# A change to a kernel

A Trainium2 kernel in Tile. Each change is traced through the code before it is run; then its result is given, and at the end why.

## The inputs

The reference program's inputs, by name, type and shape:

~~~text
L0_attn_x: float32 [16, 512, 128]
L0_attn_Wq: float32 [128, 128]
L0_attn_Wk: float32 [128, 32]
L0_attn_Wv: float32 [128, 32]
L0_attn_Wo: float32 [128, 128]
L0_ffn_Win: float32 [128, 64]
L0_ffn_bin_: float32 [64]
L0_ffn_W1: float32 [64, 16]
L0_ffn_b1: float32 [64, 16]
L0_ffn_W2: float32 [64, 16]
L0_ffn_b2: float32 [64]
L0_ffn_Wout: float32 [64, 128]
L0_ffn_bout: float32 [128]
L1_attn_W_toP: float32 [128, 64]
L1_attn_W_U: float32 [128, 64, 4]
L1_attn_W_F: float32 [128, 64]
L1_attn_W_V: float32 [64, 4]
L1_attn_W_lam: float32 [64, 64]
L1_attn_B_mat: float32 [64, 64]
L1_attn_C_mat: float32 [64, 64]
L1_attn_W_fromP: float32 [64, 128]
L1_ffn_gate_w: float32 [8, 128]
L1_ffn_w1: float32 [8, 128, 512]
L1_ffn_w2: float32 [8, 512, 128]
~~~

## The kernel

This version passes the check below.

~~~python
from contextlib import ExitStack
import concourse.bass as bass
import concourse.tile as tile
from concourse import mybir
from concourse.masks import make_causal_mask, make_identity
from concourse._compat import with_exitstack
F32 = mybir.dt.float32
U32 = mybir.dt.uint32
BF16 = mybir.dt.bfloat16
AF = mybir.ActivationFunctionType
ALU = mybir.AluOpType
AX = mybir.AxisListType
P = 128
S = 512
NT = S // P
D = 128
M = 64
HALF = 8
HD = 8
NR = 4
NG = 4
NH = NR * NG
NQP = 10
MXR = 96
E = 8
F = 512
NF = F // P
CAP = 128
EPS = 1e-5
NEG = -1.0e30
@with_exitstack
def tile_macaron(
    ctx: ExitStack,
    tc: tile.TileContext,
    x_in, wq_in, wk_in, wv_in, wo_in,
    win_in, bin_in, kw1_in, kb1_in, kw2_in, kb2_in, wout_in, bout_in,
    wtop_in, wu_in, wf_in, wvv_in, wlam_in, bmat_in, cmat_in, wfrom_in,
    gate_in, mw1_in, mw2_in,
    rope_in, rows_in,
    out,
):
    nc = tc.nc
    B = x_in.shape[0]
    PSUM = bass.MemoryType.PSUM
    const = ctx.enter_context(tc.tile_pool(name="const", bufs=1))
    x = []
    for b in range(B):
        xt = const.tile([P, NT, D], F32, name=f"x{b}")
        nc.sync.dma_start(out=xt, in_=x_in[b].rearrange("(c p) d -> p c d", p=P))
        x.append(xt)
    xnd = [tc.dram_tile([S, D], F32, name=f"xnd{b}") for b in range(B)]
    ident = const.tile([P, P], F32, name="ident")
    make_identity(nc, ident)
    mhalf = const.tile([P, NT], F32, name="mhalf")
    nc.gpsimd.memset(mhalf, -0.5)
    gate_sb = const.tile([E, D], F32, name="gate_sb")
    nc.scalar.dma_start(out=gate_sb, in_=gate_in)
    gateT = const.tile([D, E], F32, name="gateT")
    scores = const.tile([P, NT, B, E], F32, name="scores")
    probs = const.tile([P, NT, B * E], F32, name="probs")
    tokT = const.tile([CAP, B * E], F32, name="tokT")
    tokI = const.tile([CAP, B * E], U32, name="tokI")
    gainT = const.tile([CAP, B * E], F32, name="gainT")
    def layernorm(small, xt, dst):
        st = small.tile([P, NT, 6], F32, name="ln_st")
        mv = small.tile([P, NT, 2], F32, name="ln_mv")
        for c in range(NT):
            nc.vector.bn_stats(out=st[:, c, :], in_=xt[:, c, :])
        for c in range(NT):
            nc.vector.bn_aggr(out=mv[:, c, :], in_=st[:, c, :])
        ve = small.tile([P, NT], F32, name="ln_ve")
        nc.vector.tensor_scalar_add(ve, mv[:, :, 1], EPS)
        rstd = small.tile([P, NT], F32, name="ln_rstd")
        nc.gpsimd.tensor_tensor(rstd, ve, mhalf, ALU.pow)
        for c in range(NT):
            nc.vector.tensor_scalar(
                dst[:, c, :], xt[:, c, :], mv[:, c, 0:1], rstd[:, c : c + 1],
                ALU.subtract, ALU.mult,
            )
    def transposed(psum, tag, src, dst, copy):
        ps = psum.tile([P, NT, P], F32, name="ps_t", tag=tag)
        for c in range(NT):
            nc.tensor.transpose(ps[:, c, :], src[:, c, :], ident)
        copy(dst, ps.rearrange("p c q -> p (c q)"))
    def gate_scores(psum, tag, xnT, b):
        ps = psum.tile([P, NT, E], F32, name="ps_g", tag=tag)
        for c in range(NT):
            nc.tensor.matmul(ps[:, c, :], lhsT=xnT[:, bass.ts(c, P)], rhs=gateT, start=True, stop=True)
        nc.vector.tensor_copy(scores[:, :, b, :], ps)
    with ExitStack() as ph:
        cst = ph.enter_context(tc.tile_pool(name="p1_const", bufs=1))
        small = ph.enter_context(tc.tile_pool(name="p1_small", bufs=4))
        w2p = ph.enter_context(tc.tile_pool(name="p1_w2", bufs=2))
        w1p = ph.enter_context(tc.tile_pool(name="p1_w1", bufs=1))
        vap = ph.enter_context(tc.tile_pool(name="p1_va", bufs=3))
        hp = ph.enter_context(tc.tile_pool(name="p1_h", bufs=4))
        ptp = ph.enter_context(tc.tile_pool(name="p1_pt", bufs=2))
        mm = ph.enter_context(tc.tile_pool(name="p1_mm", bufs=2, space=PSUM))
        avp = ph.enter_context(tc.tile_pool(name="p1_av", bufs=1, space=PSUM))
        kap = ph.enter_context(tc.tile_pool(name="p1_ka", bufs=1, space=PSUM))
        scp = ph.enter_context(tc.tile_pool(name="p1_sc", bufs=2, space=PSUM))
        stp = ph.enter_context(tc.tile_pool(name="p1_st", bufs=2, space=PSUM))
        win = cst.tile([D, 2, M], F32, name="win")
        binc = cst.tile([P, 1], F32, name="binc")
        kw1 = cst.tile([P, HALF], F32, name="kw1")
        kb1 = cst.tile([P, HALF], F32, name="kb1")
        kw2 = cst.tile([P, HALF], F32, name="kw2")
        for a in range(2):
            rows = slice(a * M, (a + 1) * M)
            cols = slice(a * HALF, (a + 1) * HALF)
            nc.scalar.dma_start(out=win[:, a, :], in_=win_in)
            nc.scalar.dma_start(out=binc[rows, :], in_=bin_in.unsqueeze(1))
            nc.scalar.dma_start(out=kw1[rows, :], in_=kw1_in[:, cols])
            nc.scalar.dma_start(out=kb1[rows, :], in_=kb1_in[:, cols])
            nc.scalar.dma_start(out=kw2[rows, :], in_=kw2_in[:, cols])
        kb2 = cst.tile([M, 1], F32, name="kb2")
        nc.scalar.dma_start(out=kb2, in_=kb2_in.unsqueeze(1))
        wout = cst.tile([P, D], F32, name="wout")
        for a in range(2):
            nc.scalar.dma_start(out=wout[a * M : (a + 1) * M, :], in_=wout_in)
        bout = cst.tile([1, D], F32, name="bout")
        nc.scalar.dma_start(out=bout, in_=bout_in.unsqueeze(0))
        rbias = cst.tile([P, HALF], F32, name="rbias")
        nc.vector.scalar_tensor_tensor(rbias, in0=kw1, scalar=binc, in1=kb1, op0=ALU.mult, op1=ALU.add)
        w2w = cst.tile([P, HALF, D], F32, name="w2w")
        for u in range(HALF):
            nc.vector.tensor_scalar(w2w[:, u, :], wout, kw2[:, u : u + 1], 0.5, ALU.mult, ALU.mult)
        ones = cst.tile([1, P], F32, name="ones1")
        nc.gpsimd.memset(ones, 1.0)
        kcr = cst.tile([1, D], F32, name="kcr")
        kcst = cst.tile([P, NT, D], F32, name="kcst")
        KR = NR * HD
        wq = cst.tile([D, NH, HD], F32, name="wq")
        nc.scalar.dma_start(out=wq, in_=wq_in.rearrange("k (h d) -> k h d", d=HD))
        wk = cst.tile([D, 2, NR, HD], F32, name="wk")
        nc.scalar.dma_start(out=wk[:, 0, :, :], in_=wk_in.rearrange("k (h d) -> k h d", d=HD))
        wv = cst.tile([D, KR], F32, name="wv")
        nc.scalar.dma_start(out=wv, in_=wv_in)
        wo = cst.tile([D, D], F32, name="wo")
        nc.scalar.dma_start(out=wo, in_=wo_in)
        rope = cst.tile([P, 2, S], F32, name="rope")
        nc.scalar.dma_start(out=rope, in_=rope_in)
        hh = HD // 2
        wqr = cst.tile([D, NH, HD], F32, name="wqr")
        nc.vector.tensor_copy(wqr[:, :, 0:hh], wq[:, :, hh:HD])
        nc.vector.tensor_copy(wqr[:, :, hh:HD], wq[:, :, 0:hh])
        nc.vector.tensor_copy(wk[:, 1, :, 0:hh], wk[:, 0, :, hh:HD])
        nc.vector.tensor_copy(wk[:, 1, :, hh:HD], wk[:, 0, :, 0:hh])
        identb = cst.tile([P, P], BF16, name="identb")
        make_identity(nc, identb)
        causal = cst.tile([P, P], BF16, name="causal")
        make_causal_mask(nc, causal, NEG)
        QP, KP = [], []
        for i in range(NQP):
            t = cst.tile([P, NG, S], BF16, name=f"qp{i}")
            nc.gpsimd.memset(t[MXR - 32 : MXR, :, :], 0.0)
            QP.append(t)
        for i in range(3):
            t = cst.tile([P, NR, S], BF16, name=f"kp{i}")
            nc.vector.memset(t[MXR - 32 : MXR, :, :], 0.0)
            nc.vector.memset(t[MXR : MXR + 3, :, :], 1.0)
            KP.append(t)
        ROWS = slice(0, MXR + 3)
        def packed(b):
            return [QP[(NR * b + r) % NQP] for r in range(NR)], KP[b % 3]
        psg = mm.tile([D, E], F32, name="ps_gate", tag="mm")
        nc.tensor.transpose(psg, gate_sb, ident[0:E, 0:E])
        nc.vector.tensor_copy(gateT, psg)
        psc = mm.tile([1, D], F32, name="ps_kc", tag="mm")
        nc.tensor.matmul(psc, lhsT=kb2, rhs=wout[0:M, :], start=True, stop=True)
        nc.vector.tensor_add(kcr, psc, bout)
        psc = mm.tile([P, D], F32, name="ps_kc2", tag="mm")
        nc.tensor.matmul(psc, lhsT=ones, rhs=kcr, start=True, stop=True)
        for c in range(NT):
            nc.vector.tensor_scalar_mul(kcst[:, c, :], psc, 0.5)
        def norm(xt):
            st = small.tile([P, NT, 6], F32, name="ln_st")
            mv = small.tile([P, NT, 2], F32, name="ln_mv")
            for c in range(NT):
                nc.vector.bn_stats(out=st[:, c, :], in_=xt[:, c, :])
            yield
            for c in range(NT):
                nc.vector.bn_aggr(out=mv[:, c, :], in_=st[:, c, :])
            rstd = small.tile([P, NT], F32, name="ln_rstd")
            nc.vector.tensor_scalar_add(rstd, mv[:, :, 1], EPS)
            nc.gpsimd.tensor_tensor(rstd, rstd, mhalf, ALU.pow)
            yield
            yield
            xl = w2p.tile([P, NT, D], F32, name="kan_x")
            for c in range(NT):
                nc.vector.tensor_scalar(xl[:, c, :], xt[:, c, :], mv[:, c, 0:1], rstd[:, c : c + 1],
                                        ALU.subtract, ALU.mult)
            yield
            yield
            xT = yield from turned(xl, "kan_xT", w2p)
            return xl, xT
        def turned(src, name, pool):
            ps = mm.tile([P, NT, P], F32, name="ps_t", tag="mm")
            for c in range(NT):
                nc.tensor.transpose(ps[:, c, :], src[:, c, :], ident)
            yield
            dst = pool.tile([P, S], F32, name=name)
            nc.scalar.copy(dst, ps.rearrange("p c q -> p (c q)"))
            yield
            return dst
        def kan(b):
            _, xT = yield from norm(x[b])
            nc.gpsimd.tensor_tensor(x[b], x[b], kcst, ALU.add)
            ps = mm.tile([P, S], F32, name="ps_s", tag="mm")
            nc.tensor.matmul(ps, lhsT=win.rearrange("d a m -> d (a m)"), rhs=xT, start=True, stop=True)
            yield
            sk = w2p.tile([P, S], F32, name="kan_s")
            nc.scalar.copy(sk, ps)
            yield
            po = kap.tile([P, NT, D], F32, name="ps_ko")
            for u in range(HALF):
                h = hp.tile([P, S], F32, name="kan_h")
                nc.scalar.activation(h, sk, AF.Relu, bias=rbias[:, u : u + 1], scale=kw1[:, u : u + 1])
                yield
                for c in range(NT):
                    nc.tensor.matmul(po[:, c, :], lhsT=h[:, bass.ts(c, P)], rhs=w2w[:, u, :],
                                     start=(u == 0 and c == 0), stop=(u == HALF - 1), skip_group_check=True)
                yield
            nc.vector.tensor_add(x[b], po, x[b])
            yield
        def parts(src, r, dst, copies):
            copies(dst[:, 0, :], src)
            yield
            nc.gpsimd.tensor_tensor(r, src, dst[:, 0, :], ALU.subtract)
            yield
            copies(dst[:, 1, :], r)
            yield
            nc.gpsimd.tensor_tensor(dst[:, 2, :], r, dst[:, 1, :], ALU.subtract)
            yield
        def pack(to, scr, rows, first):
            for i in range(3):
                for j in range(3):
                    w = scr[i if first else j][rows]
                    k = (i * 3 + j) * HD
                    nc.sync.dma_start(out=to[k : k + HD, :, :], in_=w.rearrange("(h d) t -> d h t", d=HD))
        def attn_in(b, st):
            _, xT = yield from norm(x[b])
            pk = mm.tile([2 * KR, S], F32, name="ps_pk", tag="mm")
            nc.tensor.matmul(pk, lhsT=wk.rearrange("k w h d -> k (w h d)"), rhs=xT, start=True, stop=True)
            yield
            ka = w1p.tile([KR, S], F32, name="rope_ka")
            nc.vector.tensor_mul(ka, pk[0:KR, :], rope[0:KR, 0, :])
            kb = w1p.tile([KR, S], F32, name="rope_kb")
            nc.vector.tensor_mul(kb, pk[KR : 2 * KR, :], rope[KR : 2 * KR, 1, :])
            pa = mm.tile([P, S], F32, name="ps_pa", tag="mm")
            nc.tensor.matmul(pa, lhsT=wq.rearrange("k h d -> k (h d)"), rhs=xT, start=True, stop=True)
            yield
            k = w1p.tile([KR, S], F32, name="k")
            nc.gpsimd.tensor_tensor(k, ka, kb, ALU.add)
            ta = w1p.tile([P, S], F32, name="rope_a")
            nc.vector.tensor_mul(ta, pa, rope[:, 0, :])
            pb = mm.tile([P, S], F32, name="ps_pb", tag="mm")
            nc.tensor.matmul(pb, lhsT=wqr.rearrange("k h d -> k (h d)"), rhs=xT, start=True, stop=True)
            yield
            tb = w1p.tile([P, S], F32, name="rope_b")
            nc.vector.tensor_mul(tb, pb, rope[:, 1, :])
            pv = mm.tile([P, NT, KR], F32, name="ps_v", tag="mm")
            for c in range(NT):
                nc.tensor.matmul(pv[:, c, :], lhsT=xT[:, bass.ts(c, P)], rhs=wv, start=True, stop=True)
            yield
            q = w1p.tile([P, S], F32, name="q")
            nc.gpsimd.tensor_tensor(q, ta, tb, ALU.add)
            kpart = w1p.tile([KR, 3, S], BF16, name="kpart")
            kp_steps = parts(k, ka, kpart, nc.gpsimd.tensor_copy)
            step(kp_steps)
            va = vap.tile([P, NT, NR, 32], F32, name="va")
            nc.gpsimd.memset(va[:, :, :, HD:32], 0.0)
            nc.gpsimd.memset(va[:, :, :, HD : HD + 1], 1.0)
            nc.vector.tensor_copy(va[:, :, :, 0:HD], pv.rearrange("p c (r d) -> p c r d", d=HD))
            st["va"] = va
            yield
            qpart = w1p.tile([P, 3, S], BF16, name="qpart")
            qp_steps = parts(q, ta, qpart, nc.scalar.copy)
            while step(qp_steps):
                step(kp_steps)
                yield
            run(kp_steps)
            qp, kp = packed(b)
            scr = tc.dram_tile([3, KR, S], BF16, name=f"ks{b}")
            nc.sync.dma_start(out=scr.rearrange("i p t -> p i t"), in_=kpart)
            pack(kp, scr, slice(0, KR), False)
            scr = tc.dram_tile([3, P, S], BF16, name=f"qs{b}")
            nc.sync.dma_start(out=scr.rearrange("i p t -> p i t"), in_=qpart)
            for r in range(NR):
                while taken[0] < NR * b + r - NQP + 1:
                    yield
                pack(qp[r], scr, slice(32 * r, 32 * r + 32), True)
            yield
        def stage_in(b, st):
            yield from kan(b)
            yield from attn_in(b, st)
        BANKS = [(3, (0,)), (3, (1,)), (3, (2,)), (3, (3,)), (2, (0,)), (2, (1,)), (2, (2,)), (2, (3,)),
                 (1, (0, 1)), (1, (2, 3)), (0, (0, 1, 2, 3))]
        def in_bank(ps, gs):
            return ps.rearrange("p (u w) -> p u w", w=S // len(gs))
        def maxima(b, st):
            qp, kp = packed(b)
            for half in range(2):
                mneg = w2p.tile([P, NT, NH // 2], F32, name="mneg")
                for r in (2 * half, 2 * half + 1):
                    for c, gs in BANKS:
                        n = (c + 1) * P
                        v = in_bank(scp.tile([P, S], F32, name="ps_sc"), gs)
                        nc.tensor.matmul(v[:, :, n - P : n], lhsT=identb,
                                         rhs=causal.unsqueeze(1).to_broadcast([P, len(gs), P]),
                                         start=True, stop=False, skip_group_check=True)
                        for u, g in enumerate(gs):
                            nc.tensor.matmul(v[:, u, 0:n], lhsT=qp[r][0 : 9 * HD, g, bass.ts(c, P)],
                                             rhs=kp[0 : 9 * HD, r, 0:n],
                                             start=False, stop=(u == len(gs) - 1), skip_group_check=True)
                        h = (r % 2) * NG + gs[0]
                        nc.vector.tensor_reduce(mneg[:, c, h : h + len(gs)], v[:, :, 0:n], AX.X, ALU.max, negate=True)
                        yield
                max_rows(b, half, mneg)
        def max_rows(b, half, mneg):
            H2 = NH // 2
            ms = w2p.tile([P, NT, 3, H2], BF16, name="ms")
            r = w2p.tile([P, NT, H2], F32, name="ms_r")
            nc.vector.tensor_copy(ms[:, :, 0, :], mneg)
            nc.vector.tensor_sub(r, mneg, ms[:, :, 0, :])
            nc.vector.tensor_copy(ms[:, :, 1, :], r)
            nc.vector.tensor_sub(ms[:, :, 2, :], r, ms[:, :, 1, :])
            pm = mm.tile([3 * H2, NT, P], BF16, name="ps_m", tag="mm")
            for c in range(NT):
                nc.tensor.transpose(pm[:, c, :], ms[:, c, :, :].rearrange("p i h -> p (i h)"), identb)
            mr = w2p.tile([3 * H2, S], BF16, name="mr")
            nc.vector.tensor_copy(mr, pm.rearrange("p c q -> p (c q)"))
            scr = tc.dram_tile([3, H2, S], BF16, name=f"ms{b}_{half}")
            nc.sync.dma_start(out=scr.rearrange("i h t -> (i h) t"), in_=mr)
            for k in range(2):
                nc.sync.dma_start(out=packed(b)[0][2 * half + k][MXR : MXR + 3, :, :],
                                  in_=scr[:, k * NG : (k + 1) * NG, :])
        OFF = [0, 512, 896, 1152]
        def weights(b, st):
            qp, kp = packed(b)
            st["pt"] = {}
            for r in range(NR):
                pt = ptp.tile([P, NG, 1280], F32, name="pt")
                st["pt"][r] = pt
                for c, gs in BANKS:
                    c = NT - 1 - c
                    n = S - c * P
                    v = in_bank(stp.tile([P, S], F32, name="ps_st"), gs)
                    for u, g in enumerate(gs):
                        nc.tensor.matmul(v[:, u, 0:n], lhsT=kp[ROWS, r, bass.ts(c, P)],
                                         rhs=qp[r][ROWS, g, c * P : S], start=True, stop=True)
                    o = pt[:, gs[0] : gs[0] + len(gs), OFF[c] : OFF[c] + n]
                    nc.scalar.activation(o, v[:, :, 0:n], AF.Exp, scale=HD ** -0.5)
                    dg = o[:, :, 0:P]
                    nc.gpsimd.affine_select(out=dg, in_=dg, compare_op=ALU.is_ge, fill=0.0, base=0,
                                            pattern=[[0, len(gs)], [1, P]], channel_multiplier=-1)
                    if c == NT - 1:
                        taken[0] = NR * b + r + 1
                    yield
        def outputs(b, st, r):
            pt, va, y = st["pt"].pop(r), st["va"], st["y"]
            yield
            yield
            po = avp.tile([P, S], F32, name="ps_av")
            for c in range(NT):
                n = S - c * P
                for g in range(NG):
                    nc.tensor.matmul(po[32 * g : 32 * g + 32, c * P : S], lhsT=va[:, c, r, :],
                                     rhs=pt[:, g, OFF[c] : OFF[c] + n], start=(c == 0), stop=(c == NT - 1))
                yield
            oT = w2p.tile([P, NT, P], F32, name="oT")
            nc.scalar.copy(oT.rearrange("p c q -> p (c q)"), po)
            yield
            pq = mm.tile([P, NT, NG, 32], F32, name="ps_oq", tag="mm")
            for c in range(NT):
                nc.tensor.transpose(pq[:, c, :, :].rearrange("p r w -> p (r w)"), oT[:, c, :], ident)
            yield
            rd = small.tile([P, NT, NG, 1], F32, name="rden")
            nc.vector.reciprocal(rd, pq[:, :, :, HD : HD + 1])
            nc.vector.tensor_mul(y[:, :, r, :, :], pq[:, :, :, 0:HD], rd.to_broadcast([P, NT, NG, HD]))
            yield
        def stage_out(b, st):
            yT = yield from turned(st["y"].rearrange("p c r g d -> p c (r g d)"), "yT", w1p)
            po = mm.tile([P, NT, D], F32, name="ps_o", tag="mm")
            for c in range(NT):
                nc.tensor.matmul(po[:, c, :], lhsT=yT[:, bass.ts(c, P)], rhs=wo, start=True, stop=True)
            yield
            nc.vector.tensor_add(x[b], po, x[b])
            yield
            yield from kan(b)
            xn, xT = yield from norm(x[b])
            nc.sync.dma_start(out=xnd[b].rearrange("(c p) d -> p c d", p=P), in_=xn)
            ps = mm.tile([P, NT, E], F32, name="ps_g", tag="mm")
            for c in range(NT):
                nc.tensor.matmul(ps[:, c, :], lhsT=xT[:, bass.ts(c, P)], rhs=gateT, start=True, stop=True)
            yield
            nc.vector.tensor_copy(scores[:, :, b, :], ps)
            yield
        def step(g):
            return g is not None and next(g, g) is not g
        def run(g):
            while step(g):
                pass
        ph.enter_context(tc.manual_schedule(engines={
            mybir.EngineType.PE, mybir.EngineType.Activation, mybir.EngineType.DVE, mybir.EngineType.Pool}))
        taken = [0]
        sts = [dict() for _ in range(B)]
        run(stage_in(0, sts[0]))
        run(maxima(0, sts[0]))
        run(stage_in(1, sts[1]))
        sides = []
        def turn():
            sides[:] = [g for g in sides if step(g)]
        for b in range(B):
            sts[b]["y"] = w2p.tile([P, NT, NR, NG, HD], F32, name="y")
            wts = weights(b, sts[b])
            mxs = maxima(b + 1, sts[b + 1]) if b + 1 < B else None
            if b + 2 < B:
                sides.append(stage_in(b + 2, sts[b + 2]))
                into = sides[-1]
            for i in range(NR * len(BANKS)):
                step(wts)
                step(mxs)
                if i % len(BANKS) == 0 and i:
                    sides.append(outputs(b, sts[b], i // len(BANKS) - 1))
                if i == 13 and b > 0:
                    sides.append(stage_out(b - 1, sts[b - 1]))
                turn()
            run(mxs)
            sides.append(outputs(b, sts[b], NR - 1))
            while b + 2 < B and into in sides:
                turn()
        while sides:
            turn()
        sides.append(stage_out(B - 1, sts[B - 1]))
        while sides:
            turn()
    wexp = ctx.enter_context(tc.tile_pool(name="wexp", bufs=1))
    mw1 = wexp.tile([D, E, F], F32, name="mw1")
    mw2 = wexp.tile([P, E, NF, D], F32, name="mw2")
    for e in range(E):
        nc.scalar.dma_start(out=mw1[:, e, :], in_=mw1_in[e])
        nc.sync.dma_start(out=mw2[:, e, :, :], in_=mw2_in[e].rearrange("(c p) d -> p c d", p=P))
    def experts(last):
        with ExitStack() as ph:
            cst = ph.enter_context(tc.tile_pool(name="moe_const", bufs=1))
            gp = ph.enter_context(tc.tile_pool(name="moe_g", bufs=3))
            wp = ph.enter_context(tc.tile_pool(name="moe_w", bufs=2))
            hp = ph.enter_context(tc.tile_pool(name="moe_h", bufs=3))
            mm = ph.enter_context(tc.tile_pool(name="moe_mm", bufs=2, space=PSUM))
            php = ph.enter_context(tc.tile_pool(name="moe_ph", bufs=2, space=PSUM))
            pyp = ph.enter_context(tc.tile_pool(name="moe_py", bufs=2, space=PSUM))
            pacc = ph.enter_context(tc.tile_pool(name="moe_acc", bufs=2, space=PSUM))
            iota = cst.tile([P, S], F32, name="iota")
            nc.gpsimd.iota(iota, pattern=[[1, S]], base=0, channel_multiplier=0,
                           allow_small_or_imprecise_dtypes=True)
            mx = cst.tile([P, NT * B], F32, name="mx")
            sc3 = scores.rearrange("p c b e -> p (c b) e")
            pr3 = probs.rearrange("p c (b e) -> p (c b) e", e=E)
            nc.vector.tensor_reduce(mx, sc3, AX.X, ALU.max)
            nc.vector.tensor_sub(pr3, sc3, mx.unsqueeze(2).to_broadcast([P, NT * B, E]))
            nc.scalar.activation(pr3, pr3, AF.Exp)
            sm = cst.tile([P, NT * B], F32, name="sm")
            nc.vector.tensor_reduce(sm, pr3, AX.X, ALU.add)
            rs = cst.tile([P, NT * B], F32, name="rs")
            nc.vector.reciprocal(rs, sm)
            nc.vector.tensor_mul(pr3, pr3, rs.unsqueeze(2).to_broadcast([P, NT * B, E]))
            wk = cst.tile([P, S], F32, name="wk")
            transposed(mm, "mm", probs, wk, nc.vector.tensor_copy)
            gain = cst.tile([P, CAP], F32, name="gain")
            tok = cst.tile([P, CAP], U32, name="tok")
            for i in range(CAP // 8):
                m8 = gain[:, bass.ts(i, 8)]
                nc.vector.max(out=m8, in_=wk)
                nc.vector.max_index(tok[:, bass.ts(i, 8)], m8, wk)
                nc.vector.match_replace(out=wk, in_to_replace=m8, in_values=wk, imm_value=-1.0)
            tokf = cst.tile([P, CAP], F32, name="tokf")
            nc.vector.tensor_copy(tokf, tok)
            ps = mm.tile([P, 2, P], F32, name="ps_r", tag="mm")
            nc.tensor.transpose(ps[:, 0, :], tokf, ident)
            nc.tensor.transpose(ps[:, 1, :], gain, ident)
            nc.vector.tensor_copy(tokT, ps[:, 0, :])
            nc.vector.tensor_copy(tokI, ps[:, 0, :])
            nc.vector.tensor_scalar_mul(gainT, ps[:, 1, :], 0.5)
            def fetch(b):
                xg = gp.tile([CAP, E, D], F32, name="xg")
                for e in range(E):
                    n = b * E + e
                    nc.gpsimd.indirect_dma_start(
                        out=xg[:, e, :], out_offset=None, in_=xnd[b],
                        in_offset=bass.IndirectOffsetOnAxis(ap=tokI[:, n : n + 1], axis=0),
                    )
                return xg
            def dispatch(b, xg):
                xinT = wp.tile([D, E, CAP], F32, name="xinT")
                for half in range(2):
                    copy = nc.vector.tensor_copy if half else nc.scalar.copy
                    sl = slice(half * 4, half * 4 + 4)
                    transposed(mm, "mm", xg[:, sl, :], xinT[:, sl, :].rearrange("d e j -> d (e j)"), copy)
                return xinT
            def mlp(b, xinT):
                acc = pacc.tile([P, NT, D], F32, name="acc")
                hs, ys = {}, {}
                for step in range(E + 2):
                    if step < E:
                        e = step
                        pst = php.tile([P, NF, CAP], F32, name="ps_h")
                        for f in range(NF):
                            nc.tensor.matmul(pst[:, f, :], lhsT=mw1[:, e, bass.ts(f, P)],
                                             rhs=xinT[:, e, :], start=True, stop=True)
                        h = hp.tile([P, NF, CAP], F32, name="h")
                        nc.scalar.activation(h, pst, AF.Gelu)
                        hs[e] = h
                    if 1 <= step <= E:
                        e = step - 1
                        n = b * E + e
                        sel = hp.tile([CAP, S], F32, name="sel")
                        nc.vector.tensor_scalar(sel, iota, tokT[:, n : n + 1], None, ALU.is_equal)
                        h = hs.pop(e)
                        py = pyp.tile([CAP, D], F32, name="ps_y")
                        for f in range(NF):
                            nc.tensor.matmul(py, lhsT=h[:, f, :], rhs=mw2[:, e, f, :],
                                             start=(f == 0), stop=(f == NF - 1))
                        ye = hp.tile([CAP, D], F32, name="ye")
                        nc.vector.tensor_scalar_mul(ye, py, gainT[:, n : n + 1])
                        ys[e] = ye, sel
                    if step >= 2:
                        e = step - 2
                        ye, sel = ys.pop(e)
                        for c in range(NT):
                            nc.tensor.matmul(acc[:, c, :], lhsT=sel[:, bass.ts(c, P)], rhs=ye,
                                             start=(e == 0 and c == 0), stop=(e == E - 1),
                                             skip_group_check=True)
                nc.vector.tensor_add(x[b], acc, x[b])
                if last:
                    nc.sync.dma_start(out=out[b].rearrange("(c p) d -> p c d", p=P), in_=x[b])
            xgs = [fetch(0), fetch(1)]
            ready = dispatch(0, xgs.pop(0))
            for b in range(B):
                now = ready
                if b + 2 < B:
                    xgs.append(fetch(b + 2))
                if b + 1 < B:
                    ready = dispatch(b + 1, xgs.pop(0))
                mlp(b, now)
    experts(last=False)
    with ExitStack() as ph:
        cst = ph.enter_context(tc.tile_pool(name="ssm_const", bufs=1))
        small = ph.enter_context(tc.tile_pool(name="ssm_small", bufs=4))
        wp = ph.enter_context(tc.tile_pool(name="ssm_w", bufs=3))
        mm = ph.enter_context(tc.tile_pool(name="ssm_mm", bufs=8, space=PSUM))
        wu = cst.tile([D, M, 4], F32, name="wu")
        nc.scalar.dma_start(out=wu, in_=wu_in)
        wvb = cst.tile([D, M, 4], F32, name="wvb")
        nc.sync.dma_start(out=wvb.rearrange("p m a -> p (m a)"),
                          in_=wvv_in.rearrange("m a -> (m a)").partition_broadcast(P))
        weff = cst.tile([D, M], F32, name="weff")
        nc.scalar.dma_start(out=weff, in_=wtop_in)
        wf = cst.tile([D, M], F32, name="wf")
        nc.scalar.dma_start(out=wf, in_=wf_in)
        blocks = []
        for name, src in (("wlam", wlam_in), ("bmat", bmat_in), ("cmat", cmat_in)):
            t = cst.tile([P, P], F32, name=name)
            nc.gpsimd.memset(t, 0.0)
            for a in range(2):
                nc.sync.dma_start(out=t[a * M : (a + 1) * M, a * M : (a + 1) * M], in_=src)
            blocks.append(t)
        wlam, bmat, cmat = blocks
        wfrom = cst.tile([P, D], F32, name="wfrom")
        for a in range(2):
            nc.scalar.dma_start(out=wfrom[a * M : (a + 1) * M, :], in_=wfrom_in)
        nc.vector.tensor_mul(wu, wu, wvb)
        ws = cst.tile([D, M], F32, name="ws")
        nc.vector.tensor_reduce(ws, wu, AX.X, ALU.add)
        nc.vector.tensor_add(weff, weff, ws)
        for pair in range(B // 2):
            pt = mm.tile([P, S], F32, name="ps_t2", tag="mm")
            pf = mm.tile([P, S], F32, name="ps_f", tag="mm")
            for a in range(2):
                b = 2 * pair + a
                xl = wp.tile([P, NT, D], F32, name="xl")
                layernorm(small, x[b], xl)
                xT = wp.tile([D, S], F32, name="xT")
                transposed(mm, "mm", xl, xT, nc.scalar.copy)
                rows = slice(a * M, (a + 1) * M)
                nc.tensor.matmul(pt[rows, :], lhsT=weff, rhs=xT, start=True, stop=True)
                nc.tensor.matmul(pf[rows, :], lhsT=wf, rhs=xT, start=True, stop=True)
            t = wp.tile([P, S], F32, name="t")
            nc.vector.tensor_copy(t, pt)
            fg = wp.tile([P, S], F32, name="fg")
            nc.scalar.activation(fg, pf, AF.Sigmoid)
            pl = mm.tile([P, S], F32, name="ps_l", tag="mm")
            nc.tensor.matmul(pl, lhsT=wlam, rhs=fg, start=True, stop=True)
            lam = wp.tile([P, S], F32, name="lam")
            nc.scalar.activation(lam, pl, AF.Sigmoid)
            pu = mm.tile([P, S], F32, name="ps_u", tag="mm")
            nc.tensor.matmul(pu, lhsT=bmat, rhs=t, start=True, stop=True)
            s = wp.tile([P, S], F32, name="s")
            nc.vector.tensor_tensor_scan(s, lam, pu, 0.0, ALU.mult, ALU.add)
            pc = mm.tile([P, S], F32, name="ps_c2", tag="mm")
            nc.tensor.matmul(pc, lhsT=cmat, rhs=s, start=True, stop=True)
            tt = wp.tile([P, S], F32, name="tt")
            nc.vector.tensor_add(tt, pc, t)
            for a in range(2):
                b = 2 * pair + a
                rows = slice(a * M, (a + 1) * M)
                po = mm.tile([P, NT, D], F32, name="ps_h2", tag="mm")
                for c in range(NT):
                    nc.tensor.matmul(po[:, c, :], lhsT=tt[rows, bass.ts(c, P)], rhs=wfrom[rows, :],
                                     start=True, stop=True)
                nc.vector.tensor_add(x[b], po, x[b])
                xn = wp.tile([P, NT, D], F32, name="xl")
                layernorm(small, x[b], xn)
                nc.sync.dma_start(out=xnd[b].rearrange("(c p) d -> p c d", p=P), in_=xn)
                xT = wp.tile([D, S], F32, name="xT")
                transposed(mm, "mm", xn, xT, nc.scalar.copy)
                gate_scores(mm, "mm", xT, b)
    experts(last=True)
_INS = [
    "L0_attn_x", "L0_attn_Wq", "L0_attn_Wk", "L0_attn_Wv", "L0_attn_Wo",
    "L0_ffn_Win", "L0_ffn_bin_", "L0_ffn_W1", "L0_ffn_b1", "L0_ffn_W2", "L0_ffn_b2",
    "L0_ffn_Wout", "L0_ffn_bout",
    "L1_attn_W_toP", "L1_attn_W_U", "L1_attn_W_F", "L1_attn_W_V", "L1_attn_W_lam",
    "L1_attn_B_mat", "L1_attn_C_mat", "L1_attn_W_fromP",
    "L1_ffn_gate_w", "L1_ffn_w1", "L1_ffn_w2",
]
_OUTS = [((16, 512, 128), "float32")]
def _constants():
    import numpy as np
    f = np.float32
    half = HD // 2
    inv = (f(1.0) / np.power(f(10000.0), np.arange(half, dtype=f) / f(half))).astype(f)
    fr = (np.arange(S, dtype=f)[None, :] * inv[:, None]).astype(f)
    cos, sin = np.cos(fr).astype(f), np.sin(fr).astype(f)
    d = np.arange(P) % HD
    rope = np.stack([cos[d % half], np.where((d < half)[:, None], -sin[d % half], sin[d % half])], axis=1)
    w = np.arange(P) % 32
    rows = np.stack(
        [w // 8 == g for g in range(NG)] + [w < 16, w == 16, w >= 16, w == 0], axis=1
    )
    return {"rope": np.ascontiguousarray(rope, dtype=f), "rows": np.ascontiguousarray(rows.astype(f))}
def kernel(**inputs):
    import numpy as _np
    import concourse.bacc as _bacc
    import concourse.tile as _tile
    from concourse import mybir as _mybir
    from concourse.bass_utils import run_bass_kernel_spmd as _run
    nc = _bacc.Bacc("TRN2", target_bir_lowering=False, num_devices=1)
    given = {name: _np.ascontiguousarray(inputs[name]) for name in _INS}
    given.update(_constants())
    arrays, args = {}, []
    for name, a in given.items():
        arrays[f"in_{name}_dram"] = a
        args.append(nc.dram_tensor(f"in_{name}_dram", a.shape, _mybir.dt.from_np(a.dtype), kind="ExternalInput").ap())
    for i, (shape, dtype) in enumerate(_OUTS):
        dt = _mybir.dt.from_np(_np.dtype(dtype))
        args.append(nc.dram_tensor(f"out_{i}_dram", shape, dt, kind="ExternalOutput").ap())
    with _tile.TileContext(nc) as tc:
        tile_macaron(tc, *args)
    r = _run(nc, [arrays], core_ids=[0])
    got = tuple(r.results[0][f"out_{i}_dram"] for i in range(len(_OUTS)))
    return got[0]
~~~

## The check

Each version is built for the chip and then run in the instruction-level simulator with its race detector on. The run must end, and the outputs must be finite and agree with the reference within bounds. A version can fail by a data race, a semaphore race, a deadlock, NaN or inf, wrong values, a read of memory that it has not written, or a refusal by the build. The simulator fills memory that was never written with NaN and refuses most reads of bytes that still belong to an earlier tile. Tile gives a tile its slot at its first write; tiles of one tag take their slots in the order in which the code first writes them, while other ready work may be reordered; a deadlock over slots is found when the kernel is built. The race detector takes semaphore waits and drains, with what follows from them, as order. Queue order serves between TensorE's matmuls and transposes, except in the row-tile case below; on another engine it does not order a compute instruction's write after an earlier compute instruction's read, whatever the distance. It also counts as data races, when nothing orders them, two engines on one PSUM bank and 32-partition quadrant, reads included; two matmuls from different row tiles of one tiling mode into one bank and quadrant; and two Pool instructions in which different Q7 cores both read or both write the same 16 partitions, the cores being counted from each operand's start partition. A wait on an engine's compute instruction covers its earlier compute instructions. Most reads of SBUF or PSUM bytes last written under another tensor's name are refused, padding included.

## Change 1, to the kernel above

~~~diff
--- before.py
+++ after.py
@@ -46,8 +46,10 @@
     x = []
     for b in range(B):
         xt = const.tile([P, NT, D], F32, name=f"x{b}")
-        nc.sync.dma_start(out=xt, in_=x_in[b].rearrange("(c p) d -> p c d", p=P))
         x.append(xt)
+    def load(b):
+        nc.sync.dma_start(out=x[b], in_=x_in[b].rearrange("(c p) d -> p c d", p=P))
+    load(0)
     xnd = [tc.dram_tile([S, D], F32, name=f"xnd{b}") for b in range(B)]
     ident = const.tile([P, P], F32, name="ident")
     make_identity(nc, ident)
@@ -93,7 +95,7 @@
         w2p = ph.enter_context(tc.tile_pool(name="p1_w2", bufs=2))
         w1p = ph.enter_context(tc.tile_pool(name="p1_w1", bufs=1))
         vap = ph.enter_context(tc.tile_pool(name="p1_va", bufs=3))
-        hp = ph.enter_context(tc.tile_pool(name="p1_h", bufs=4))
+        hp = ph.enter_context(tc.tile_pool(name="p1_h", bufs=5))
         ptp = ph.enter_context(tc.tile_pool(name="p1_pt", bufs=2))
         mm = ph.enter_context(tc.tile_pool(name="p1_mm", bufs=2, space=PSUM))
         avp = ph.enter_context(tc.tile_pool(name="p1_av", bufs=1, space=PSUM))
@@ -121,58 +123,47 @@
         bout = cst.tile([1, D], F32, name="bout")
         nc.scalar.dma_start(out=bout, in_=bout_in.unsqueeze(0))
         rbias = cst.tile([P, HALF], F32, name="rbias")
-        nc.vector.scalar_tensor_tensor(rbias, in0=kw1, scalar=binc, in1=kb1, op0=ALU.mult, op1=ALU.add)
         w2w = cst.tile([P, HALF, D], F32, name="w2w")
-        for u in range(HALF):
-            nc.vector.tensor_scalar(w2w[:, u, :], wout, kw2[:, u : u + 1], 0.5, ALU.mult, ALU.mult)
         ones = cst.tile([1, P], F32, name="ones1")
-        nc.gpsimd.memset(ones, 1.0)
         kcr = cst.tile([1, D], F32, name="kcr")
         kcst = cst.tile([P, NT, D], F32, name="kcst")
         KR = NR * HD
         wq = cst.tile([D, NH, HD], F32, name="wq")
-        nc.scalar.dma_start(out=wq, in_=wq_in.rearrange("k (h d) -> k h d", d=HD))
+        nc.sync.dma_start(out=wq, in_=wq_in.rearrange("k (h d) -> k h d", d=HD))
         wk = cst.tile([D, 2, NR, HD], F32, name="wk")
-        nc.scalar.dma_start(out=wk[:, 0, :, :], in_=wk_in.rearrange("k (h d) -> k h d", d=HD))
+        nc.sync.dma_start(out=wk[:, 0, :, :], in_=wk_in.rearrange("k (h d) -> k h d", d=HD))
         wv = cst.tile([D, KR], F32, name="wv")
-        nc.scalar.dma_start(out=wv, in_=wv_in)
+        nc.sync.dma_start(out=wv, in_=wv_in)
         wo = cst.tile([D, D], F32, name="wo")
-        nc.scalar.dma_start(out=wo, in_=wo_in)
+        nc.sync.dma_start(out=wo, in_=wo_in)
         rope = cst.tile([P, 2, S], F32, name="rope")
-        nc.scalar.dma_start(out=rope, in_=rope_in)
+        nc.sync.dma_start(out=rope, in_=rope_in)
+        for b in range(1, B):
+            load(b)
         hh = HD // 2
         wqr = cst.tile([D, NH, HD], F32, name="wqr")
-        nc.vector.tensor_copy(wqr[:, :, 0:hh], wq[:, :, hh:HD])
-        nc.vector.tensor_copy(wqr[:, :, hh:HD], wq[:, :, 0:hh])
-        nc.vector.tensor_copy(wk[:, 1, :, 0:hh], wk[:, 0, :, hh:HD])
-        nc.vector.tensor_copy(wk[:, 1, :, hh:HD], wk[:, 0, :, 0:hh])
         identb = cst.tile([P, P], BF16, name="identb")
-        make_identity(nc, identb)
         causal = cst.tile([P, P], BF16, name="causal")
-        make_causal_mask(nc, causal, NEG)
-        QP, KP = [], []
-        for i in range(NQP):
-            t = cst.tile([P, NG, S], BF16, name=f"qp{i}")
-            nc.gpsimd.memset(t[MXR - 32 : MXR, :, :], 0.0)
-            QP.append(t)
-        for i in range(3):
-            t = cst.tile([P, NR, S], BF16, name=f"kp{i}")
-            nc.vector.memset(t[MXR - 32 : MXR, :, :], 0.0)
-            nc.vector.memset(t[MXR : MXR + 3, :, :], 1.0)
-            KP.append(t)
+        QP = [cst.tile([P, NG, S], BF16, name=f"qp{i}") for i in range(NQP)]
+        KP = [cst.tile([P, NR, S], BF16, name=f"kp{i}") for i in range(3)]
         ROWS = slice(0, MXR + 3)
         def packed(b):
             return [QP[(NR * b + r) % NQP] for r in range(NR)], KP[b % 3]
-        psg = mm.tile([D, E], F32, name="ps_gate", tag="mm")
-        nc.tensor.transpose(psg, gate_sb, ident[0:E, 0:E])
-        nc.vector.tensor_copy(gateT, psg)
-        psc = mm.tile([1, D], F32, name="ps_kc", tag="mm")
-        nc.tensor.matmul(psc, lhsT=kb2, rhs=wout[0:M, :], start=True, stop=True)
-        nc.vector.tensor_add(kcr, psc, bout)
-        psc = mm.tile([P, D], F32, name="ps_kc2", tag="mm")
-        nc.tensor.matmul(psc, lhsT=ones, rhs=kcr, start=True, stop=True)
-        for c in range(NT):
-            nc.vector.tensor_scalar_mul(kcst[:, c, :], psc, 0.5)
+        ph.enter_context(tc.manual_schedule(engines={
+            mybir.EngineType.PE, mybir.EngineType.Activation, mybir.EngineType.DVE, mybir.EngineType.Pool}))
+        def step(g):
+            return g is not None and next(g, g) is not g
+        def run(g):
+            while step(g):
+                pass
+        held = [0]
+        def bank(shape, dtype, name):
+            while held[0] == 2:
+                yield
+            held[0] += 1
+            return mm.tile(shape, dtype, name=name, tag="mm")
+        def freed():
+            held[0] -= 1
         def norm(xt):
             st = small.tile([P, NT, 6], F32, name="ln_st")
             mv = small.tile([P, NT, 2], F32, name="ln_mv")
@@ -195,31 +186,38 @@
             xT = yield from turned(xl, "kan_xT", w2p)
             return xl, xT
         def turned(src, name, pool):
-            ps = mm.tile([P, NT, P], F32, name="ps_t", tag="mm")
+            ps = yield from bank([P, NT, P], F32, "ps_t")
             for c in range(NT):
                 nc.tensor.transpose(ps[:, c, :], src[:, c, :], ident)
             yield
             dst = pool.tile([P, S], F32, name=name)
             nc.scalar.copy(dst, ps.rearrange("p c q -> p (c q)"))
+            freed()
             yield
             return dst
         def kan(b):
             _, xT = yield from norm(x[b])
             nc.gpsimd.tensor_tensor(x[b], x[b], kcst, ALU.add)
-            ps = mm.tile([P, S], F32, name="ps_s", tag="mm")
+            ps = yield from bank([P, S], F32, "ps_s")
             nc.tensor.matmul(ps, lhsT=win.rearrange("d a m -> d (a m)"), rhs=xT, start=True, stop=True)
             yield
             sk = w2p.tile([P, S], F32, name="kan_s")
             nc.scalar.copy(sk, ps)
+            freed()
             yield
             po = kap.tile([P, NT, D], F32, name="ps_ko")
-            for u in range(HALF):
-                h = hp.tile([P, S], F32, name="kan_h")
-                nc.scalar.activation(h, sk, AF.Relu, bias=rbias[:, u : u + 1], scale=kw1[:, u : u + 1])
+            hs = []
+            for t in range(HALF + 1):
+                if t < HALF:
+                    h = hp.tile([P, S], F32, name="kan_h")
+                    nc.scalar.activation(h, sk, AF.Relu, bias=rbias[:, t : t + 1], scale=kw1[:, t : t + 1])
+                    hs.append(h)
+                if t > 0:
+                    u = t - 1
+                    for c in range(NT):
+                        nc.tensor.matmul(po[:, c, :], lhsT=hs[u][:, bass.ts(c, P)], rhs=w2w[:, u, :],
+                                         start=(u == 0 and c == 0), stop=(u == HALF - 1), skip_group_check=True)
                 yield
-                for c in range(NT):
-                    nc.tensor.matmul(po[:, c, :], lhsT=h[:, bass.ts(c, P)], rhs=w2w[:, u, :],
-                                     start=(u == 0 and c == 0), stop=(u == HALF - 1), skip_group_check=True)
                 yield
             nc.vector.tensor_add(x[b], po, x[b])
             yield
@@ -240,26 +238,29 @@
                     nc.sync.dma_start(out=to[k : k + HD, :, :], in_=w.rearrange("(h d) t -> d h t", d=HD))
         def attn_in(b, st):
             _, xT = yield from norm(x[b])
-            pk = mm.tile([2 * KR, S], F32, name="ps_pk", tag="mm")
+            pk = yield from bank([2 * KR, S], F32, "ps_pk")
             nc.tensor.matmul(pk, lhsT=wk.rearrange("k w h d -> k (w h d)"), rhs=xT, start=True, stop=True)
             yield
             ka = w1p.tile([KR, S], F32, name="rope_ka")
             nc.vector.tensor_mul(ka, pk[0:KR, :], rope[0:KR, 0, :])
             kb = w1p.tile([KR, S], F32, name="rope_kb")
             nc.vector.tensor_mul(kb, pk[KR : 2 * KR, :], rope[KR : 2 * KR, 1, :])
-            pa = mm.tile([P, S], F32, name="ps_pa", tag="mm")
+            freed()
+            pa = yield from bank([P, S], F32, "ps_pa")
             nc.tensor.matmul(pa, lhsT=wq.rearrange("k h d -> k (h d)"), rhs=xT, start=True, stop=True)
             yield
             k = w1p.tile([KR, S], F32, name="k")
             nc.gpsimd.tensor_tensor(k, ka, kb, ALU.add)
             ta = w1p.tile([P, S], F32, name="rope_a")
             nc.vector.tensor_mul(ta, pa, rope[:, 0, :])
-            pb = mm.tile([P, S], F32, name="ps_pb", tag="mm")
+            freed()
+            pb = yield from bank([P, S], F32, "ps_pb")
             nc.tensor.matmul(pb, lhsT=wqr.rearrange("k h d -> k (h d)"), rhs=xT, start=True, stop=True)
             yield
             tb = w1p.tile([P, S], F32, name="rope_b")
             nc.vector.tensor_mul(tb, pb, rope[:, 1, :])
-            pv = mm.tile([P, NT, KR], F32, name="ps_v", tag="mm")
+            freed()
+            pv = yield from bank([P, NT, KR], F32, "ps_v")
             for c in range(NT):
                 nc.tensor.matmul(pv[:, c, :], lhsT=xT[:, bass.ts(c, P)], rhs=wv, start=True, stop=True)
             yield
@@ -272,6 +273,7 @@
             nc.gpsimd.memset(va[:, :, :, HD:32], 0.0)
             nc.gpsimd.memset(va[:, :, :, HD : HD + 1], 1.0)
             nc.vector.tensor_copy(va[:, :, :, 0:HD], pv.rearrange("p c (r d) -> p c r d", d=HD))
+            freed()
             st["va"] = va
             yield
             qpart = w1p.tile([P, 3, S], BF16, name="qpart")
@@ -290,6 +292,42 @@
                 while taken[0] < NR * b + r - NQP + 1:
                     yield
                 pack(qp[r], scr, slice(32 * r, 32 * r + 32), True)
+            yield
+        def prepare():
+            nc.vector.scalar_tensor_tensor(rbias, in0=kw1, scalar=binc, in1=kb1, op0=ALU.mult, op1=ALU.add)
+            nc.gpsimd.memset(ones, 1.0)
+            psc = yield from bank([1, D], F32, "ps_kc")
+            nc.tensor.matmul(psc, lhsT=kb2, rhs=wout[0:M, :], start=True, stop=True)
+            nc.vector.tensor_add(kcr, psc, bout)
+            freed()
+            yield
+            psc = yield from bank([P, D], F32, "ps_kc2")
+            nc.tensor.matmul(psc, lhsT=ones, rhs=kcr, start=True, stop=True)
+            for c in range(NT):
+                nc.vector.tensor_scalar_mul(kcst[:, c, :], psc, 0.5)
+            freed()
+            for u in range(HALF):
+                nc.vector.tensor_scalar(w2w[:, u, :], wout, kw2[:, u : u + 1], 0.5, ALU.mult, ALU.mult)
+                if u == HALF // 2:
+                    yield
+            yield
+            nc.vector.tensor_copy(wqr[:, :, 0:hh], wq[:, :, hh:HD])
+            nc.vector.tensor_copy(wqr[:, :, hh:HD], wq[:, :, 0:hh])
+            nc.vector.tensor_copy(wk[:, 1, :, 0:hh], wk[:, 0, :, hh:HD])
+            nc.vector.tensor_copy(wk[:, 1, :, hh:HD], wk[:, 0, :, 0:hh])
+            make_identity(nc, identb)
+            make_causal_mask(nc, causal, NEG)
+            yield
+            for i in range(NQP):
+                nc.gpsimd.memset(QP[i][MXR - 32 : MXR, :, :], 0.0)
+                if i < 3:
+                    nc.vector.memset(KP[i][MXR - 32 : MXR, :, :], 0.0)
+                    nc.vector.memset(KP[i][MXR : MXR + 3, :, :], 1.0)
+                yield
+            psg = yield from bank([D, E], F32, "ps_gate")
+            nc.tensor.transpose(psg, gate_sb, ident[0:E, 0:E])
+            nc.vector.tensor_copy(gateT, psg)
+            freed()
             yield
         def stage_in(b, st):
             yield from kan(b)
@@ -316,7 +354,7 @@
                         h = (r % 2) * NG + gs[0]
                         nc.vector.tensor_reduce(mneg[:, c, h : h + len(gs)], v[:, :, 0:n], AX.X, ALU.max, negate=True)
                         yield
-                max_rows(b, half, mneg)
+                sides.append(max_rows(b, half, mneg))
         def max_rows(b, half, mneg):
             H2 = NH // 2
             ms = w2p.tile([P, NT, 3, H2], BF16, name="ms")
@@ -325,16 +363,21 @@
             nc.vector.tensor_sub(r, mneg, ms[:, :, 0, :])
             nc.vector.tensor_copy(ms[:, :, 1, :], r)
             nc.vector.tensor_sub(ms[:, :, 2, :], r, ms[:, :, 1, :])
-            pm = mm.tile([3 * H2, NT, P], BF16, name="ps_m", tag="mm")
+            yield
+            yield
+            pm = yield from bank([3 * H2, NT, P], BF16, "ps_m")
             for c in range(NT):
                 nc.tensor.transpose(pm[:, c, :], ms[:, c, :, :].rearrange("p i h -> p (i h)"), identb)
+            yield
             mr = w2p.tile([3 * H2, S], BF16, name="mr")
             nc.vector.tensor_copy(mr, pm.rearrange("p c q -> p (c q)"))
+            freed()
             scr = tc.dram_tile([3, H2, S], BF16, name=f"ms{b}_{half}")
             nc.sync.dma_start(out=scr.rearrange("i h t -> (i h) t"), in_=mr)
             for k in range(2):
                 nc.sync.dma_start(out=packed(b)[0][2 * half + k][MXR : MXR + 3, :, :],
                                   in_=scr[:, k * NG : (k + 1) * NG, :])
+            yield
         OFF = [0, 512, 896, 1152]
         def weights(b, st):
             qp, kp = packed(b)
@@ -371,70 +414,80 @@
             oT = w2p.tile([P, NT, P], F32, name="oT")
             nc.scalar.copy(oT.rearrange("p c q -> p (c q)"), po)
             yield
-            pq = mm.tile([P, NT, NG, 32], F32, name="ps_oq", tag="mm")
+            pq = yield from bank([P, NT, NG, 32], F32, "ps_oq")
             for c in range(NT):
                 nc.tensor.transpose(pq[:, c, :, :].rearrange("p r w -> p (r w)"), oT[:, c, :], ident)
             yield
             rd = small.tile([P, NT, NG, 1], F32, name="rden")
             nc.vector.reciprocal(rd, pq[:, :, :, HD : HD + 1])
             nc.vector.tensor_mul(y[:, :, r, :, :], pq[:, :, :, 0:HD], rd.to_broadcast([P, NT, NG, HD]))
+            freed()
             yield
         def stage_out(b, st):
             yT = yield from turned(st["y"].rearrange("p c r g d -> p c (r g d)"), "yT", w1p)
-            po = mm.tile([P, NT, D], F32, name="ps_o", tag="mm")
+            po = yield from bank([P, NT, D], F32, "ps_o")
             for c in range(NT):
                 nc.tensor.matmul(po[:, c, :], lhsT=yT[:, bass.ts(c, P)], rhs=wo, start=True, stop=True)
             yield
             nc.vector.tensor_add(x[b], po, x[b])
+            freed()
             yield
             yield from kan(b)
             xn, xT = yield from norm(x[b])
             nc.sync.dma_start(out=xnd[b].rearrange("(c p) d -> p c d", p=P), in_=xn)
-            ps = mm.tile([P, NT, E], F32, name="ps_g", tag="mm")
+            ps = yield from bank([P, NT, E], F32, "ps_g")
             for c in range(NT):
                 nc.tensor.matmul(ps[:, c, :], lhsT=xT[:, bass.ts(c, P)], rhs=gateT, start=True, stop=True)
             yield
             nc.vector.tensor_copy(scores[:, :, b, :], ps)
-            yield
-        def step(g):
-            return g is not None and next(g, g) is not g
-        def run(g):
-            while step(g):
-                pass
+            freed()
+            yield
         ph.enter_context(tc.manual_schedule(engines={
             mybir.EngineType.PE, mybir.EngineType.Activation, mybir.EngineType.DVE, mybir.EngineType.Pool}))
         taken = [0]
         sts = [dict() for _ in range(B)]
-        run(stage_in(0, sts[0]))
-        run(maxima(0, sts[0]))
-        run(stage_in(1, sts[1]))
         sides = []
+        TURNS = NR * len(BANKS)
         def turn():
             sides[:] = [g for g in sides if step(g)]
-        for b in range(B):
-            sts[b]["y"] = w2p.tile([P, NT, NR, NG, HD], F32, name="y")
-            wts = weights(b, sts[b])
+        def finish(*gs):
+            while any(g in sides for g in gs):
+                turn()
+        first = stage_in(0, sts[0])
+        step(first)
+        sides.append(prepare())
+        sides.append(first)
+        for _ in range(18):
+            turn()
+        second = stage_in(1, sts[1])
+        sides.append(second)
+        finish(first)
+        into = second
+        for b in range(-1, B):
+            wts = weights(b, sts[b]) if b >= 0 else None
             mxs = maxima(b + 1, sts[b + 1]) if b + 1 < B else None
-            if b + 2 < B:
-                sides.append(stage_in(b + 2, sts[b + 2]))
-                into = sides[-1]
-            for i in range(NR * len(BANKS)):
+            if b >= 0:
+                sts[b]["y"] = w2p.tile([P, NT, NR, NG, HD], F32, name="y")
+            for i in range(TURNS):
                 step(wts)
                 step(mxs)
-                if i % len(BANKS) == 0 and i:
+                if b >= 0 and i and i % len(BANKS) == 0:
                     sides.append(outputs(b, sts[b], i // len(BANKS) - 1))
-                if i == 13 and b > 0:
+                if b > 0 and i == 13:
                     sides.append(stage_out(b - 1, sts[b - 1]))
+                if b + 3 < B and i == TURNS - 12:
+                    ahead = stage_in(b + 3, sts[b + 3])
+                    sides.append(ahead)
                 turn()
-            run(mxs)
-            sides.append(outputs(b, sts[b], NR - 1))
-            while b + 2 < B and into in sides:
-                turn()
-        while sides:
-            turn()
+            step(mxs)
+            if b >= 0:
+                sides.append(outputs(b, sts[b], NR - 1))
+            if b + 2 < B:
+                finish(into)
+                into = ahead
+        finish(*sides)
         sides.append(stage_out(B - 1, sts[B - 1]))
-        while sides:
-            turn()
+        finish(*sides)
     wexp = ctx.enter_context(tc.tile_pool(name="wexp", bufs=1))
     mw1 = wexp.tile([D, E, F], F32, name="mw1")
     mw2 = wexp.tile([P, E, NF, D], F32, name="mw2")
~~~

### Trace

**1. The hunks, in order.**
- x loads: `load(0)` first, the others after `rope`. Same tiles `x{b}`.
- `p1_h` goes from 4 to 5 slots.
- Constants: DMAs move to `nc.sync`; computations move to `prepare()`.
- `ph.enter_context(tc.manual_schedule(` now also appears early; the later one stays.
- `bank`/`freed` count the two slots of tag "mm".
- `kan`: unit t's Relu precedes unit t-1's matmuls.
- `max_rows` becomes a generator appended to `sides`.
- Driver: the loop starts at b=-1, and `stage_in(b + 3)` starts at `i == TURNS - 12`. `run(mxs)` and the full drain are gone; `finish(into)` remains.

**2. Space.** In bytes per partition, small tiles padded to 32: const 39488; p1_const 68672 (QP and KP being 53248); small 4×224=896; w2 2×11712=23424; w1 20480; va 6144; h 5×2048=10240; pt 2×20480=40960. The sum is 210304. The usable size is about 208 KiB, so about 2,500 remain. PSUM is unchanged: 2+1+1+2+2 = 8 banks.

**3. Are the moved constants written before they are read?** `step(first)` traces only bn_stats of x[0]. `prepare` then precedes `first` in `sides`. Turn 1 writes rbias, ones, kcr. Turn 2 writes kcst and w2w 0..4, and turn 3 the rest of w2w. Turn 4 writes wqr, wk's second half, identb, causal. `first` reads kcst in turn 7, rbias in turn 9, w2w in turn 11. The QP memsets run over turns 5 to 14, gateT in turn 15. `first` packs at about turn 44. Every writer is traced first. `kb2` with `wout[0:M, :]` and the other operands are as before, on the same engines.

**4. The "mm" tag.** `while held[0] == 2: yield` precedes each tile, and its first write follows at once. `freed()` follows the tracing of the last reader. A third tile therefore never precedes the release of the one whose slot it takes.

**5. QP, KP and the wait on `taken`.** `stage_in(b+3)` packs r when taken >= 4b+3+r, which is the old user 4b+2+r plus one. KP[(b+3)%3] is weights(b)'s buffer, but the packing is step 44 of the stage and the loop over b ends 12 turns after its start. Can `finish(into)` spin for ever? `stage_in(b+2)` needs at most 4b+2, reached at i=21. It ends near i=33, so `finish(into)` usually takes no turn at all. `max_rows` of half 1 traces its DMA by i=3 of the next loop; `weights` needs those rows at i=22.

**6. The one "ps_ko" bank: steps of stage_in(b+3).** `kap` has `bufs=1`. With TURNS=44, the stage is appended at i=32 and stepped in that turn:
- 32 bn_stats; 33 bn_aggr and pow; 34 empty; 35 xl; 36 empty
- 37 transposes; 38 copy; 39 `ps_s`; 40 `sk`
- 41 t=0; 42 empty; 43 t=1, the first matmuls into the new `po`

i=43 is the last trip of the loop.

**7. Steps of stage_out(b-1), b ≥ 1.** Appended at i=13:
- 13 transposes; 14 copy; 15 `ps_o`; 16 add
- 17 bn_stats; 18; 19; 20 xl; 21; 22 transposes; 23 copy; 24 `ps_s`; 25 `sk`
- 26 t=0, then t at 26+2t: t=8 at i=42; 43 empty
- next turn: `nc.vector.tensor_add(x[b], po, x[b])`

Do waits in `bank` move these? `stage_in(b+2)` is at step 12 at i=0, so it holds a bank from 21 to 22 and from 23 to 27. At 22 it frees before stage_out asks. At 24 stage_out takes the second bank, and only `max_rows`, later in the list, waits a turn. At 37 and 39 stage_in(b+3) finds a bank, since `outputs` r=2 asks only at 40. No shift.

**8. What is issued between.** Take b=1: stage_in(4) and stage_out(0). At i=43 TensorE gets the new `po` matmul, whose slot is still held by stage_out(0)'s `po`. Its last matmuls (i=42) are already ahead, so TensorE alone is not blocked by itself. The release needs the VectorE add, which is not yet traced.

After i=43, `step(mxs)` only appends `max_rows`. `finish(into)` finds stage_in(3) gone and takes no turn. The b=2 loop begins at i=0 with `step(wts)` and `step(mxs)`, both before `turn()`. `maxima(3)` traces the causal matmul and the score matmul into `ps_sc`, then `nc.vector.tensor_reduce(mneg[...], v[:, :, 0:n], ...)`. Only then does `turn()` trace stage_out(0)'s add.

**9. Following the orders.** PE, DVE, Activation and Pool are all under `manual_schedule`, taken here as keeping the written order on each.
- TensorE: new `po` matmul (waits for the `kap` slot), then maxima(3)'s matmuls.
- VectorE: `tensor_reduce` (waits for maxima(3)'s matmuls), then the add that frees the `kap` slot.

The add stands behind the reduce, the reduce behind the matmuls, the matmuls behind the `po` matmul, and that behind the add. The cycle is closed. Does another slot break it? There is only one, and nothing else reads the old `po`. With the written order kept on TensorE, as taken above, the later matmuls do not overtake.

**10. Could the old drive have had it?** There stage_in(b+2) began at i=0 and its kan ended before stage_out's, begun at i=13, reached its own `po`; the two accumulators did not meet.

**11. Remaining places.** First and second at the start: first's add is in turn 27, second's first `po` matmul in turn 30, so they are apart. w1p tiles: stage_in's attention parts are 44 turns apart. `p1_h`: at most two live per kan, and five slots. Whether a second nested `manual_schedule` is accepted is not shown.

**12. Weighing.** The slot cycle on `ps_ko` occurs on the fixed written order, first at the passage from b=1 to b=2, and is met when the kernel is built. The remaining doubts are how strictly the manual schedule holds the order and the nested context. The forecast is a deadlock over slots.

Verdict before the run: it deadlocks (chance of passing: 13 in 100).

### Result

The version deadlocked.

~~~text
DeadlockException: Deadlock detected!
Tile ps_ko_2391 (needed by I-2427, InstMatmult from kernel.py::218) is waiting for a slot of tag 'ps_ko' (without tag= or offset=, a tile's tag is its name) of pool 'p1_ka' (bufs=1); all of that tag's slots are held by ps_ko_2070.
If the tiles on a line above must be live at the same time, raise bufs= for their tag or give some of them another tag.
  line 711, in kernel: with _tile.TileContext(nc) as tc:
~~~

## Trying a fix

Steps 8 and 9 found it. ps_ko_2391, needed by I-2427, is likely stage_in(4)'s `po`; ps_ko_2070 is likely stage_out(0)'s, in the only slot (bufs=1). A repair must trace the freeing add before any new `po` matmul; a holder flag in `kan` does so for every pair of stages.

~~~diff
--- before.py
+++ after.py
@@ -158,4 +158,5 @@
                 pass
         held = [0]
+        ko_busy = [False]
         def bank(shape, dtype, name):
             while held[0] == 2:
@@ -206,4 +207,7 @@
             freed()
             yield
+            while ko_busy[0]:
+                yield
+            ko_busy[0] = True
             po = kap.tile([P, NT, D], F32, name="ps_ko")
             hs = []
@@ -221,4 +225,5 @@
                 yield
             nc.vector.tensor_add(x[b], po, x[b])
+            ko_busy[0] = False
             yield
         def parts(src, r, dst, copies):
~~~

The flag falls only after the add is traced, so no second accumulator is written earlier. stage_in waits from i=41 to i=0 of the next loop, three turns; its add comes at i=18, before stage_out asks at i=26, and its packing ends near i=36. No wait holds an "mm" bank, two `kan_s` slots suffice, and space is unchanged. A fault hidden behind the deadlock, such as a race, remains the smaller risk. Chance of passing: 87 in 100.

The patched version passed the check.

The run confirms that the order is now accepted and that no fault hidden behind the deadlock shows in the check; it was not a run on a chip. The patch cures the fault for the check. It gives up the overlap of two `kan` unit loops: `stage_in` pauses three turns, its first Relu included, where a one-turn delay of the first matmul would already follow the add. The try's "must" is too strict: tracing the add ahead of the `tensor_reduce` of `maxima(3)` would break this cycle too. `ps_av`, also single-slot, still rests on turn spacing alone.

## Why change 1 failed

The deciding rule is that under `manual_schedule` each listed engine keeps the order in which the code writes its work, so a tile waiting for the single slot also holds back what stands behind it on TensorE. The message confirms the slot wait.

`bufs=1` also stands in the starting kernel. There `stage_in(b + 2)` began at i=0 and traced its add at i=25, before `stage_out`'s first `po` matmul at i=27.

On a chip. The build stops while the instructions are being ordered, so no program exists and nothing reaches a chip.

The trace in hindsight. Steps 6 to 9 decided it, and their cause fits the message. Two asides are false.
- Step 1, "the full drain are gone": after the loop, `finish(*sides)` replaces `while sides: turn()` and still drains every side.
- Step 11, "44 turns apart": `first` and `second` are 19 turns apart, since `step(first)` runs before the 18 turns (adds in turns 27 and 46).

The results settle step 12's doubt about the nested `manual_schedule`: the build went on to ordering, and the patched version passed with it. They also bear out step 9's assumption of kept order. The exact pair stays likely, because the message prints no loop index.

To carry over. When generators in a manual schedule are started earlier, list for each tag whose slots can all be held, in any pool, the turn of the new tile's first write and of the last use of the tile whose slot it takes. If the write is traced first, check whether that last use waits, through the kept order of any engine, for work that stands behind the write.
